# Segmented GRU followed by a capacity-limited expert feed-forward layer

A Trainium2 kernel in raw Bass, and a series of changes to it. Each change is traced through the code, then its result is given.

The kernel runs a GRU over 16 segments of four sequences at once, 64 columns per step, for 20 rough steps with fp16 high parts only and then exact steps with high and low parts. The tensor engine forms the gates in PSUM while also filling the input projections `gi`, the scalar engine applies sigmoid and tanh, the gpsimd engine forms z times the held state, and the vector engine forms the candidate's input and the new state. `halves` holds the split state in two alternating buffers, and counting semaphores such as `gates_mm`, `sig_done`, `high_ready`, `state_done` and `last_low_ready` order the engines. A check compares segment ends with the following starts, and afterwards tokens are listed per expert, gathered, sent through two matmuls and scatter-added to the output.

## The inputs

The reference program's inputs, by name, type and shape:

~~~text
x: float32 [4, 512, 512]
cond_2048: float32 [4, 512]
L0_cond_W_ih: float32 [512, 1536]
L0_cond_W_hh: float32 [512, 1536]
L0_cond_b_ih: float32 [1536]
L0_cond_b_hh: float32 [1536]
L0_ffn_Wg: float32 [512, 4]
L0_ffn_bg: float32 [4]
L0_ffn_W1: float32 [4, 512, 2048]
L0_ffn_W2: float32 [4, 2048, 512]
~~~

## The kernel

This version passes the check below. Parts that the changes do not touch are left out, as marked.

~~~python
from contextlib import ExitStack
import numpy as np
import concourse.bass as bass
from concourse import mybir
ALU = mybir.AluOpType
ACT = mybir.ActivationFunctionType
AX = mybir.AxisListType
RMAX = bass.bass_isa.ReduceOp.max
F32 = mybir.dt.float32
F16 = mybir.dt.float16
BF16 = mybir.dt.bfloat16
I32 = mybir.dt.int32
P = 128
SEG = 16
BURN = 8
ROUGH = 20
FILLED = 24
TOL = float(2.0 ** -20)
SCALE_TO = 10
HIDDEN_TO = float(2.0 ** -16)
WHH, STATE, W1, W2, WIH, X0, BIAS, X1 = range(8)
SEARCH_BITS = 3
SEARCH_PASSES = 10
def gru_moe(nc, x, x_t, cond_t, w_ih, w_hh, b_ih, b_hh, wg, bg, w1, w2, hs_rows, out):
    NB, T, D = x.shape
    N = NB * T
    E, _, H = w1.shape
    CAP = N // E
    L = T // SEG
    COLS = NB * SEG
    KD = D // P
    KH = H // P
    NT = N // P
    NG = CAP // P
    ROW = D + E
    GCOLS = 512
    NC_ = N // GCOLS
    STEPS_C = GCOLS // COLS
    NCAND = 2 ** SEARCH_BITS
    GI_RING = 3
    assert 2 * COLS == P and KD == 4 and NC_ == 4 and STEPS_C == BURN == 8 and NG == 4 and E == 4
    with ExitStack() as ctx:
        def sb(name, shape, dt=F32):
            return ctx.enter_context(nc.sbuf_tensor(name, shape, dt))
        def sem(name):
            return ctx.enter_context(nc.semaphore(name))
        ps = ctx.enter_context(nc.psum_tensor("ps", [P, 8, 512], F32))
# ... lines 48 to 52 left out
        CHUNK_GI = 3 * KD * GCOLS
        gi_rz = big[:, :].bitcast(F16).rearrange("p (n j q) -> p n j q", n=NC_, j=KD)[:, :, :, 0:4 * GCOLS].rearrange(
            "p n j (i g c) -> p n j i g c", i=2, g=2)
        WM = KD * H
# ... lines 57 to 62 left out
        def take(n):
            later[0] += n
            return big[:, later[0] - n:later[0]]
# ... lines 66 to 72 left out
        CHUNKS, CHUNK = 4, WM // 4
# ... lines 74 to 82 left out
        HID_RING = 4
# ... lines 84 to 86 left out
        gone = [KD * 3 * D]
        def gru_tmp(n):
            gone[0] += n
            return wa[:, gone[0] - n:gone[0]]
        rz = gru_tmp(2 * KD * COLS).rearrange("p (j g c) -> p j g c", j=KD, g=2)
        rn = gru_tmp(KD * COLS).rearrange("p (j c) -> p j c", j=KD)
        cand_in = gru_tmp(KD * COLS).rearrange("p (j c) -> p j c", j=KD)
        cand = gru_tmp(KD * COLS).rearrange("p (j c) -> p j c", j=KD)
        zh = gru_tmp(KD * COLS).rearrange("p (j c) -> p j c", j=KD)
        wz = sb("wz", [P, KD, COLS])
        zh_s = zh[:, :, :].rearrange("p j (b s) -> p j b s", s=SEG)
        assert gone[0] <= KD * H
        ocand = sb("ocand", [P, KD, COLS])
        ocand_s = ocand[:, :, :].rearrange("p j (b s) -> p j b s", s=SEG)
        halves = sb("halves", [P, 2, KD, 2, COLS], F16)
        halves_s = halves[:, :, :, :, :].rearrange("p d k i (b s) -> p d k i b s", s=SEG)
        diag = sb("diag", [P, 2, P], BF16)
        carried = sb("carried", [P, 2, KD, COLS])
        gap = wb[:, 0:KD * COLS]
# ... lines 106 to 156 left out
        slot_no = sb("slot_no", [P, CAP], F16)
        tok_id = sb("tok_id", [P, NT], F16)
        idx = sb("idx", [P, NG], I32)
        idx_out = sb("idx_out", [P, NG], I32)
        p_out = sb("p_out", [P, NG])
        turn = sb("turn", [P, KD, P + E])
        turn_ps = ps[:, :, 0:2 * (P + E)].rearrange("p (n b) (k c) -> p n b k c", b=2, k=2)
        gate_ps = ps[:, 0:4, 0:3 * COLS].rearrange("p j (g c) -> p j g c", g=3)
        names = """small_loaded out_init consts_pool consts_dve bias_ready
             gi_mm gi_high gi_low gi_kept diag_ready sig_done wz_done gates_known gi_known x_known wih_high wih_split whh_high x_high x_split peak_ready peak_known chain whh_ready zh_done warmed high_ready state_done low_ready last_low_ready gates_mm rn_done
            candin_ready tanh_done ocand_done start_saved check_a worst_ready worst_mm flag_ready
            gru_over turned probs_in rows_copied rows_stored steps_made exp_in exp_done
            above_ready turn_ready shares_added chunk_peaks total_mm masks_ready eq_mm sel_ready pos_mm pos_ready slots_ready list_mm idx_ready
            gathered tok_turned tokT_ready ffn1_mm hid_ready ffn2_mm y_ready scattered latched w_peak w_peak_all w_scaled w_high w_low prep hid_made hid_high y_scaled tok_high
            tables sp_waited pool_waited dve_waited pe_waited act_waited pool_consts""".split()
        S = {name: sem(name) for name in names}
        S["stage_loaded"] = [sem(f"stage_loaded_{c}") for c in range(4)]
        S["wih_loaded"] = [sem(f"wih_loaded_{g}") for g in range(3)]
        S["whh_loaded"] = [sem(f"whh_loaded_{k}") for k in range(KD)]
# ... lines 176 to 178 left out
        wih_src = w_ih.rearrange("(k p) m -> p k m", p=P)
        w_src = {W1: w1.rearrange("e (c p) h -> e p c h", p=P),
                 W2: w2.rearrange("e (c k p) d -> e p c k d", p=P, c=CHUNKS)}
        rows_dst = hs_rows.rearrange("(c n v) d -> v c n d", v=2, c=COLS)
        ROWS_B = 4
        HIGH, LOW = 0, 1
        W2_SPLIT_AT = (4, 6, 8, 10)
        PRODUCTS = ((HIGH, HIGH), (HIGH, LOW), (LOW, HIGH))
        INJECT = 2
        ORDER = ((INJECT, 0, 0), (INJECT, 1, 0), (INJECT, 2, 0), (HIGH, 1, 0), (HIGH, 2, 0), (HIGH, 0, 0),
                 (LOW, 0, 0), (HIGH, 1, 1), (LOW, 1, 0), (HIGH, 2, 1), (INJECT, 3, 0), (HIGH, 0, 1),
                 (HIGH, 1, 2), (LOW, 1, 1), (LOW, 2, 1), (HIGH, 0, 2), (LOW, 0, 1), (HIGH, 0, 3),
                 (LOW, 0, 2), (LOW, 0, 3), (HIGH, 1, 3), (LOW, 1, 3), (LOW, 1, 2), (LOW, 2, 0),
                 (HIGH, 2, 3), (LOW, 2, 2), (LOW, 2, 3), (HIGH, 2, 2), (LOW, 3, 0), (LOW, 3, 3),
                 (HIGH, 3, 3), (LOW, 3, 1), (HIGH, 3, 0), (LOW, 3, 2), (HIGH, 3, 1), (HIGH, 3, 2))
        FILLS = (13, 2, 2, 1)
        FILL_STEP = sum(FILLS)
        GI_MMS = 12 * KD * 3
        assert FILL_STEP * STEPS_C == GI_MMS
        CHUNK_ORDER = (3, 0, 1, 2)
        WHH_PIECES = 3 * KD
        WHH_AT = {5: (0, 1), 6: (2, 3), 7: (4, 5), 8: (6, 7), 13: (8, 9), 14: (10,), 15: (11,)}
        GI_TO = float(2.0 ** -16)
        BIAS_TO = float(2.0 ** -8)
        LOW_BY = "DDDD"
        POOL_LOWS = LOW_BY.count("P")
        TILES = tuple((CHUNK_ORDER[0], m) for m in range(12)) + tuple(
            (c, 4 * g + j) for c in CHUNK_ORDER[1:] for j in range(KD) for g in range(3))
        def rz_count(t):
            return sum(m < 8 for _, m in TILES[:t])
        def split_by(i):
            return 12 + 3 * (i + (i % STEPS_C == STEPS_C - 1)) // 2
        def x_scale(q):
            return scale[:, X1:X1 + 1] if q else scale[:, X0:X0 + 1]
        def made(i):
            return KD * i
        def lows(i):
            return KD * (i - ROUGH)
        MADE_ROUND, STEPS_ROUND = KD * (L + 1), KD * L
        FIRST = BURN + L
        MADE_F, LOWS_F, STEPS_F = made(FIRST), lows(FIRST), KD * FIRST
        @block.sync
        def _(sp):
# ... lines 222 to 261 left out
        def _(pe):
            def bank_free(t):
                if t >= 4:
                    pe.wait_ge(S["gi_kept"], t - 3)
            pe.wait_ge(S["x_loaded"][0], 16)
            for m in range(12):
# ... lines 268 to 270 left out
                for k in range(KD):
                    mm = pe.matmul(ps[:, 4 + m % 4, :], wih_sb[:, k, m * P:(m + 1) * P], x_first[:, k, :],
                                   start=(k == 0), stop=(k == KD - 1))
                mm.then_inc(S["gi_mm"], 1)
            def fill(first, last):
                for n in range(first, last):
# ... lines 277 to 281 left out
                    if left == 0:
                        if n % GI_MMS == 0:
                            pe.wait_ge(S["wih_split"], KD)
                            pe.wait_ge(S["x_split"], KD * (q + 1))
                        bank_free(tile)
                    mm = pe.matmul(ps[:, 4 + tile % 4, :], wih_parts[:, w, k, m * P:(m + 1) * P],
                                   x_parts[:, q, t, k, :], start=(left == 0), stop=(left == KD * 3 - 1))
                    if left == KD * 3 - 1:
                        mm.then_inc(S["gi_mm"], 1)
            def unit(h, j, k, src, products, stop):
                for w in products:
                    for g in range(3):
                        mm = pe.matmul(gate_ps[:, j, g, :], whh_parts[:, k, w, (4 * g + j) * P:(4 * g + j + 1) * P],
                                       halves[:, src, k, h, :], start=False,
                                       stop=(stop and w == products[-1]), skip_group_check=True)
                if stop:
                    mm.then_inc(S["gates_mm"], 1)
            def inject(j, c, cols, parts, steps):
                pe.wait_ge(S["rn_done"], steps + j + 1)
                for part in parts:
                    pe.matmul(gate_ps[:, j, 0:2, :], diag[:, 1 if c in (1, 2) else 0, :], gi_rz[:, c, j, part, :, cols],
                              start=(part == HIGH), stop=False, skip_group_check=True)
            def place(i):
                return (i // STEPS_C + CHUNK_ORDER[0]) % NC_, slice(i % STEPS_C * COLS, (i % STEPS_C + 1) * COLS)
            def gates_rough(src, i):
                n = FILL_STEP * i
                for k in range(KD):
                    fill(n + sum(FILLS[:k]), n + sum(FILLS[:k + 1]))
                    if k == 0 and i % STEPS_C == 0:
                        pe.wait_ge(S["gi_high"], 8 * (i // STEPS_C) + 8)
                    pe.wait_ge(S["high_ready"], made(i) + k + 1)
                    for j in range(KD):
                        if k == 0:
                            inject(j, *place(i), (HIGH,), KD * i)
                        unit(HIGH, j, k, src, (HIGH,), k == KD - 1)
# ... lines 317 to 347 left out
            def run(base, low_base, steps):
                for c in range(NC_):
                    with pe.Fori(0, STEPS_C // 2) as i:
                        for u in range(2):
                            done = KD * STEPS_C * c + 4 * u
                            gates(u, c, bass.ds(2 * COLS * i + u * COLS, COLS), base + 8 * i + done,
                                  low_base + 8 * i + done, steps + 8 * i + done)
            def any_apart(count):
                pe.wait_ge(S["worst_ready"], count)
                pe.matmul(ps[0:1, 4, 0:1], worst[:, 2:3], ones[:, 0:1], start=True, stop=True).then_inc(S["worst_mm"], 1)
# ... lines 358 to 370 left out
            def states_of(n, k):
                return hs[:, k, 2 * n + 1:2 * n + 3, :].rearrange("p l c -> p (l c)")
# ... lines 373 to 404 left out
            def token_list(e):
                for n in range(NT):
                    pe.wait_ge(S["slots_ready"], NT * e + n + 1)
                    for g in range(NG):
                        mm = pe.matmul(ps[:, 6, g:g + 1], slots[:, n, g * P:(g + 1) * P], tok_id[:, n:n + 1],
                                       start=(n == 0 and g == 0), stop=(n == NT - 1), skip_group_check=True)
                mm.then_inc(S["list_mm"], 1)
            def turn_tokens(e):
                pe.wait_ge(S["gathered"], 16 * NG * e + 16 * NG)
                for g in range(NG):
                    for k in range(KD):
                        mm = pe.transpose(ps[:, 4 + g, k * P:(k + 1) * P], tokrow[:, g, k * P:(k + 1) * P],
                                          ident[:, :])
                    mm.then_inc(S["tok_turned"], 1)
# ... lines 419 to 450 left out
        def _(act):
# ... lines 452 to 459 left out
            act.wait_ge(S["bias_ready"], 1)
            def wih_high(k):
                act.activation(wih_parts[:, HIGH, k, :], wih_sb[:, k, :], ACT.Copy,
                               scale=scale[:, WIH:WIH + 1]).then_inc(S["wih_high"], 1)
            def whh_high(k):
                act.activation(whh_parts[:, k, HIGH, :], whh_sb[:, k, :], ACT.Copy,
                               scale=scale[:, WHH:WHH + 1]).then_inc(S["whh_high"], 1)
            def x_high(q, k):
                if q > 0 and k == 0:
                    act.wait_ge(S["x_split"], KD * q)
                act.activation(x_parts[:, q, HIGH, k, :], xT[:, q + 1, k, :], ACT.Copy,
                               scale=x_scale(q)).then_inc(S["x_high"], 1)
            def keep_tile(t, q, sc, g_sc):
                c, m = TILES[t]
                act.wait_ge(S["gi_mm"], t + 1)
                if m < 8:
                    if rz_count(t) >= GI_RING:
                        act.wait_ge(S["gi_low"], rz_count(t) - GI_RING + 1)
                    act.activation(gi_full[:, rz_count(t) % GI_RING, :], ps[:, 4 + t % 4, :], ACT.Identity,
                                   bias=bias_gi[:, q, m:m + 1], scale=sc).then_inc(S["gi_kept"], 1)
                else:
                    act.activation(gi[:, c, m % 4, 2, :], ps[:, 4 + t % 4, :], ACT.Identity, bias=bsum_g[:, m:m + 1],
                                   scale=g_sc).then_inc(S["gi_kept"], 1)
            def first_tile(m):
                keep_tile(m, 0, gi_scale[:, 0:1], gates_scale[:, 0:1])
                if m < 8:
                    act.wait_ge(S["gi_kept"], m + 1)
                    rz_high(m)
            def rz_high(t):
                c, m = TILES[t]
                act.activation(gi_rz[:, c, m % 4, HIGH, m // 4, :], gi_full[:, rz_count(t) % GI_RING, :], ACT.Copy
                               ).then_inc(S["gi_high"], 1)
            def tile(t):
                q = 1 if TILES[t][0] in (1, 2) else 0
                keep_tile(t, q, GI_TO, un_gi[:, q:q + 1])
            act.wait_ge(S["x_known"], 1)
            for m in range(4):
                first_tile(m)
# ... lines 498 to 505 left out
            first_tile(6)
            act.wait_ge(S["gates_known"], 1)
            whh_high(0)
            first_tile(7)
            whh_high(1)
            whh_high(2)
            first_tile(8)
            whh_high(3)
            for m in range(9, 12):
                first_tile(m)
            def step(base):
                def sig(j):
                    act.wait_ge(S["gates_mm"], base + j + 1)
                    act.activation(rz[:, j, :, :], gate_ps[:, j, 0:2, :], ACT.Sigmoid,
                                   scale=un_gates[:, 0:1]).then_inc(S["sig_done"], 1)
                def kept_of(j):
                    act.wait_ge(S["sig_done"], base + j + 1)
                    act.activation(wz[:, j, :], rz[:, j, 1, :], ACT.Identity, bias=scale[:, STATE:STATE + 1],
                                   scale=neg_scale[:, 0:1]).then_inc(S["wz_done"], 1)
                def tanh(j):
                    act.wait_ge(S["candin_ready"], base + j + 1)
                    act.activation(cand[:, j, :], cand_in[:, j, :], ACT.Tanh,
                                   scale=un_gates[:, 0:1]).then_inc(S["tanh_done"], 1)
                for f, j in ((sig, 0), (sig, 1), (kept_of, 0), (sig, 2), (tanh, 0), (kept_of, 1), (tanh, 1), (sig, 3),
                             (kept_of, 2), (tanh, 2), (kept_of, 3), (tanh, 3)):
                    f(j)
            act.wait_ge(S["gi_known"], 1)
            for i in range(FIRST + L):
                step(KD * i)
                if i == 2 * STEPS_C:
                    act.wait_ge(S["whh_ready"], WHH_PIECES)
                if i >= FILLED:
                    continue
                for t in range(12 + 3 * i // 2, 12 + 3 * (i + 1) // 2):
# ... lines 540 to 542 left out
            def run(steps, n):
                with act.Fori(0, n // 2) as i:
                    for u in range(2):
                        step(steps + 8 * i + 4 * u)
# ... lines 547 to 563 left out
            def w_high(which, c, order):
                if c == 0:
                    act.wait_ge(S["w_scaled"], order + 1)
                act.activation(w_parts[which][:, HIGH, c * CHUNK:(c + 1) * CHUNK], stage[:, c * CHUNK:(c + 1) * CHUNK],
                               ACT.Copy, scale=scale[:, which:which + 1]).then_inc(S["w_high"], 1)
            def tokens_high(e):
                for g in range(NG):
                    act.wait_ge(S["tok_turned"], NG * e + g + 1)
                    act.copy(tokT[:, HIGH, :, g * P:(g + 1) * P],
                             ps[:, 4 + g, :].rearrange("p (k c) -> p k c", k=KD)).then_inc(S["tok_high"], 1)
            def hidden(e):
                for m in range(KH):
# ... lines 576 to 578 left out
                    act.activation(hid_full[:, m % HID_RING, :], ps[:, m % 2, :], ACT.Gelu,
                                   scale=un_hid_in[:, 0:1]).then_inc(S["hid_made"], 1)
                    act.wait_ge(S["hid_made"], KH * e + m + 1)
                    act.activation(hid[:, HIGH, m, :], hid_full[:, m % HID_RING, :], ACT.Copy,
                                   scale=hid_scale[:, 0:1]).then_inc(S["hid_high"], 1)
                    if m in W2_SPLIT_AT:
                        w_high(W2, W2_SPLIT_AT.index(m), 2 * e + 1)
# ... lines 586 to 595 left out
        def _(pool):
# ... lines 597 to 622 left out
            pool.affine_select(out=earlier[:, :, :], in_=earlier[:, :, :], compare_op=ALU.is_ge, fill=1.0, base=0,
                               pattern=[[-1, E], [1, E]], channel_multiplier=0).then_inc(S["consts_pool"], 1)
            pool.wait_ge(S["peak_ready"], 1)
            pool.partition_all_reduce(peak_all[:, WIH:BIAS + 1], peak[:, WIH:BIAS + 1], P, RMAX).then_inc(S["peak_known"], 1)
            pool.wait_ge(S["peak_ready"], 2)
            pool.partition_all_reduce(peak_all[:, 0:2], peak[:, 0:2], P, RMAX).then_inc(S["peak_known"], 1)
            pool.wait_ge(S["peak_ready"], 3)
            pool.partition_all_reduce(peak_all[:, X1:X1 + 1], peak[:, X1:X1 + 1], P, RMAX).then_inc(S["peak_known"], 1)
            pool.wait_ge(S["consts_dve"], 1)
            pool.tensor_tensor(warm[:, :], ones[:, 0:1], ones[:, 0:1], ALU.mult).then_inc(S["warmed"], 1)
            def step(before, after, dst, base, low):
                def carry(j):
                    pool.wait_ge(S["sig_done"], base + (j + 1))
                    if not isinstance(base, int):
                        pool.sem_inc(S["pool_waited"], 1)
                    pool.tensor_tensor(zh[:, j, :], rz[:, j, 1, :], before(j), ALU.mult).then_inc(S["zh_done"], 1)
                def low_part(j):
                    pool.wait_ge(S["state_done"], base + (j + 1 - KD * (ROUGH - 1)))
                    if not isinstance(base, int):
                        pool.sem_inc(S["pool_waited"], 1)
                    pool.tensor_tensor(halves[:, dst, j, LOW, :], after(j), halves[:, dst, j, HIGH, :], ALU.subtract
                                       ).then_inc(S["low_ready"], 1 + (KD - POOL_LOWS if j == POOL_LOWS - 1 else 0))
# ... lines 645 to 649 left out
            def held(i):
                if i < ROUGH:
                    return lambda j: halves[:, i % 2, j, HIGH, :]
                if i < FIRST:
                    return lambda j: carried[:, i % 2, j, :]
                return lambda j: hs[:, j, i - FIRST, :]
            def kept(l):
                return lambda j: hs[:, j, bass.ds(l, 1), :].rearrange("p o c -> p (o c)")
            for i in range(FIRST + L):
                step(held(i), held(i + 1), 1 - i % 2, KD * i, i >= ROUGH - 1)
            def run(steps):
                with pool.Fori(0, L // 2) as i:
                    for u in range(2):
                        step(kept(2 * i + u), kept(2 * i + (u + 1)), 1 - u, steps + 8 * i + 4 * u, True)
# ... lines 664 to 673 left out
            def gather(e):
                pool.wait_ge(S["idx_ready"], e + 1)
                pool.sem_inc(S["pool_waited"], 1)
                for g in range(NG):
                    pool.indirect_dma_start(
                        out=tokrow[:, g, :], out_offset=None, in_=hs_rows,
                        in_offset=bass.IndirectOffsetOnAxis(ap=idx[:, g:g + 1], axis=0)).then_inc(S["gathered"], 16)
            def scatter(e, g):
                pool.wait_ge(S["y_ready"], NG * e + g + 1)
                pool.sem_inc(S["pool_waited"], 1)
                pool.indirect_dma_start(
                    out=out.rearrange("b t d -> (b t) d"),
                    out_offset=bass.IndirectOffsetOnAxis(ap=idx_out[:, g:g + 1], axis=0),
                    in_=y[:, g, :], in_offset=None, compute_op=ALU.add).then_inc(S["scattered"], 16)
            def peak_of(which, order):
                pool.wait_ge(S["w_peak"], order + 1)
                pool.sem_inc(S["pool_waited"], 1)
                pool.partition_all_reduce(peak_all[:, which:which + 1], peak[:, which:which + 1], P, RMAX
                                          ).then_inc(S["w_peak_all"], 1)
# ... lines 693 to 710 left out
        def _(dve):
# ... lines 712 to 715 left out
            dve.memset(selp[:, :, 0:NT], 0.0)
            dve.memset(halves[:, 0, :, :, :], 0.0).then_inc(S["high_ready"], KD)
            dve.sem_inc(S["rn_done"], KD)
            for i in range(SEARCH_PASSES):
# ... lines 720 to 730 left out
            def link(ins):
                link_n[0] += 1
                ins.then_inc(S["chain"], 1)
                dve.wait_ge(S["chain"], link_n[0])
            def pow2(cols):
                link(dve.tensor_scalar(peak_all[:, cols], peak_all[:, cols], 1e-30, None, ALU.max))
# ... lines 737 to 743 left out
            dve.tensor_reduce(chunk_peak[:, 3:4], x_first, AX.XY, ALU.max, apply_absolute_value=True
                              ).then_inc(S["chain"], 1)
            for g in range(3):
                dve.wait_ge(S["wih_loaded"][g], 16)
                dve.tensor_reduce(chunk_peak[:, g:g + 1], wih_sb[:, :, g * D:(g + 1) * D], AX.XY, ALU.max,
                                  apply_absolute_value=True).then_inc(S["chain"], 1)
            link_n[0] += 4
            dve.wait_ge(S["consts_pool"], 1)
# ... lines 752 to 759 left out
            dve.tensor_reduce(peak[:, STATE:STATE + 1], h0[:, :, :], AX.XY, ALU.max, apply_absolute_value=True)
            dve.wait_ge(S["peak_known"], 1)
            link(dve.tensor_scalar(peak_all[:, WIH:WIH + 1], peak_all[:, WIH:WIH + 1], 1e-30, None, ALU.max))
            link(dve.reciprocal(bias_room[:, :], peak_all[:, WIH:WIH + 1]))
# ... lines 764 to 767 left out
            def gi_scales(q):
                link(dve.scalar_tensor_tensor(gi_scale[:, q:q + 1], scale[:, WIH:WIH + 1], GI_TO,
                                              scale[:, X0 if q == 0 else X1:(X0 if q == 0 else X1) + 1],
                                              ALU.mult, ALU.mult))
                link(dve.tensor_scalar(bias_gi[:, q, :], bsum[:, 0:8], gi_scale[:, q:q + 1], None, ALU.mult))
            gi_scales(0)
            dve.sem_inc(S["x_known"], 1)
            def rz_high(t):
                c, m = TILES[t]
                dve.wait_ge(S["gi_kept"], t + 1)
                dve.tensor_copy(gi_rz[:, c, m % 4, HIGH, m // 4, :], gi_full[:, rz_count(t) % GI_RING, :]
                                ).then_inc(S["gi_high"], 1)
            def rz_low(t):
                c, m = TILES[t]
                dve.wait_ge(S["gi_high"], rz_count(t + 1))
                dve.tensor_tensor(gi_rz[:, c, m % 4, LOW, m // 4, :], gi_full[:, rz_count(t) % GI_RING, :],
                                  gi_rz[:, c, m % 4, HIGH, m // 4, :], ALU.subtract).then_inc(S["gi_low"], 1)
            for m in range(4):
                rz_low(m)
            def wih_low(k):
                dve.wait_ge(S["wih_high"], k + 1)
                dve.scalar_tensor_tensor(wih_parts[:, LOW, k, :], wih_sb[:, k, :], scale[:, WIH:WIH + 1],
                                         wih_parts[:, HIGH, k, :], ALU.mult, ALU.subtract).then_inc(S["wih_split"], 1)
            def x_low(qk):
                q, k = qk
                dve.wait_ge(S["x_high"], KD * q + k + 1)
                dve.scalar_tensor_tensor(x_parts[:, q, LOW, k, :], xT[:, q + 1, k, :],
                                         x_scale(q),
                                         x_parts[:, q, HIGH, k, :], ALU.mult, ALU.subtract).then_inc(S["x_split"], 1)
            for k in range(KD):
                dve.wait_ge(S["whh_loaded"][k], 16)
                ins = dve.tensor_reduce(chunk_peak[:, k:k + 1], whh_sb[:, k, :], AX.X, ALU.max, apply_absolute_value=True)
                if k < KD - 1:
                    wih_low(k)
                if k in (1, 2):
                    rz_low(3 + k)
            link(ins)
# ... lines 805 to 808 left out
            rz_low(6)
            dve.wait_ge(S["peak_known"], 2)
            pow2(slice(WHH, STATE + 1))
            dve.tensor_tensor(un_gates[:, :], unscale[:, WHH:WHH + 1], unscale[:, STATE:STATE + 1], ALU.mult)
# ... lines 813 to 824 left out
            dve.sem_inc(S["peak_ready"], 1)
            dve.wait_ge(S["peak_known"], 3)
            link(dve.tensor_tensor(peak_all[:, X1:X1 + 1], peak_all[:, X1:X1 + 1], bias_room[:, :], ALU.max))
            pow2(slice(X1, X1 + 1))
# ... lines 829 to 837 left out
            def whh_low(n):
                k, g = divmod(n, 3)
                cols = slice(g * D, (g + 1) * D)
                dve.wait_ge(S["whh_high"], k + 1)
                dve.scalar_tensor_tensor(whh_parts[:, k, LOW, cols], whh_sb[:, k, cols], scale[:, WHH:WHH + 1],
                                         whh_parts[:, k, HIGH, cols], ALU.mult, ALU.subtract).then_inc(S["whh_ready"], 1)
            def step(gi_n, after, src, base, low, moved=False, between=()):
                dst = 1 - src
# ... lines 846 to 849 left out
                else:
                    old = lambda a, j: a[:, j, :]
                    ocand_, zh_ = ocand, zh
                    high_of = lambda j: halves[:, dst, j, HIGH, :]
                def reset(j):
                    dve.wait_ge(S["sig_done"], base + j + 1)
                    dve.scalar_tensor_tensor(rn[:, j, :], gate_ps[:, j, 2, :], bhn_s[:, j:j + 1], rz[:, j, 0, :],
                                             ALU.add, ALU.mult).then_inc(S["rn_done"], 1)
                def candidate_in(j):
                    dve.wait_ge(S["rn_done"], base + (KD + j + 1))
                    dve.tensor_tensor(cand_in[:, j, :], rn[:, j, :], gi_n(j), ALU.add).then_inc(S["candin_ready"], 1)
                def one_less_z(j):
                    dve.wait_ge(S["tanh_done"], base + j + 1)
                    dve.wait_ge(S["wz_done"], base + j + 1)
                    dve.tensor_tensor(ocand[:, j, :], wz[:, j, :], cand[:, j, :], ALU.mult).then_inc(S["ocand_done"], 1)
                def blend(j):
                    dve.wait_ge(S["zh_done"], base + j + 1)
                    dve.wait_ge(S["ocand_done"], base + j + 1)
                    dve.tensor_tensor(high_of(j), old(ocand_, j), old(zh_, j), ALU.add).then_inc(S["high_ready"], 1)
                def keep_state(j):
                    dve.tensor_tensor(after(j), old(ocand_, j), old(zh_, j), ALU.add).then_inc(S["state_done"], 1)
                def first_column(after_too):
                    if after_too:
                        link(dve.tensor_scalar(hs_s[:, :, 0, :, 0:1], h0[:, :, :].unsqueeze(3),
                                               scale[:, STATE:STATE + 1], None, ALU.mult))
                    link(dve.tensor_scalar(halves_s[:, dst, :, HIGH, :, 0:1], h0[:, :, :].unsqueeze(3),
                                           scale[:, STATE:STATE + 1], None, ALU.mult))
                def other_work(j):
                    for f, n in between:
                        f(n)
                def low_part(j):
                    dve.wait_ge(S["state_done"], base + (j + 1 - KD * (ROUGH - 1)))
                    whole = hs[:, j, 0, :] if moved else after(j)
                    dve.tensor_tensor(halves[:, dst, j, LOW, :], whole, halves[:, dst, j, HIGH, :], ALU.subtract
                                      ).then_inc(S["last_low_ready"], 1 + (POOL_LOWS if j == KD - 1 else 0))
                exact = ((reset, 0), (candidate_in, 0), (reset, 1), (candidate_in, 1), (reset, 2),
                         (one_less_z, 0), (candidate_in, 2), (blend, 0), (keep_state, 0), (one_less_z, 1),
                         (low_part, 0), (blend, 1), (reset, 3), (candidate_in, 3), (one_less_z, 2),
                         (keep_state, 1), (blend, 2), (low_part, 1), (one_less_z, 3), (keep_state, 2), (blend, 3),
                         (keep_state, 3), (low_part, 2), (low_part, 3))
                rough = ((reset, 0), (candidate_in, 0), (reset, 1), (candidate_in, 1), (one_less_z, 0), (reset, 2),
                         (blend, 0), (candidate_in, 2), (one_less_z, 1), (reset, 3), (blend, 1), (candidate_in, 3),
                         (one_less_z, 2), (blend, 2), (one_less_z, 3), (blend, 3), (other_work, 0))
                for n, (f, j) in enumerate(exact if low else rough):
                    f(j)
                    if moved and n == 0:
                        first_column(low)
                if low:
                    other_work(0)
            def shift(count, ends, starts, starts_all):
                for k in range(KD):
                    ins = dve.tensor_copy(starts(k), ends(k))
                ins.then_inc(S["start_saved"], 1)
                dve.wait_ge(S["start_saved"], 3 * count + 1)
                dve.tensor_copy(halves[:, 0, :, HIGH, :], starts_all).then_inc(S["start_saved"], 1)
                dve.wait_ge(S["start_saved"], 3 * count + 2)
                dve.sem_inc(S["high_ready"], KD)
                dve.tensor_tensor(halves[:, 0, :, LOW, :], starts_all, halves[:, 0, :, HIGH, :],
                                  ALU.subtract).then_inc(S["start_saved"], 1)
                dve.wait_ge(S["start_saved"], 3 * count + 3)
                dve.sem_inc(S["low_ready"], KD)
                dve.sem_inc(S["last_low_ready"], KD)
            def next_start(count):
                shift(count, lambda k: hs_s[:, k, L, :, 0:SEG - 1], lambda k: hs_s[:, k, 0, :, 1:SEG],
                      hs[:, :, 0, :])
            for i in range(FIRST + L):
# ... lines 916 to 918 left out
                if s == 0 and i <= FILLED:
                    dve.wait_ge(S["gi_kept"], 12 * (q + 1))
                if moved and i == FIRST - 1:
                    after = lambda j: hs_s[:, j, 0, :, 1:SEG]
                elif i < FIRST:
                    after = lambda j, i=i: carried[:, (i + 1) % 2, j, :]
                else:
                    after = lambda j, i=i: hs[:, j, i - FIRST + 1, :]
                between = []
                if i < FILLED:
                    for t in range(split_by(i - 1), split_by(i)):
                        if TILES[t][1] < 8:
                            between += [(rz_high, t), (rz_low, t)]
                if 1 <= s <= KD and q < 2:
                    between.append((x_low, (q + 1, s - 1)))
                for n in WHH_AT.get(i, ()):
                    between.append((whh_low, n))
                step(lambda j, c=c, cols=cols: gi[:, c, j, 2, cols], after, i % 2, KD * i, i >= ROUGH - 1, moved, between)
            def run(steps):
                with dve.Fori(0, NC_) as c:
                    with dve.Fori(0, STEPS_C // 2) as i:
                        for u in range(2):
                            slot = STEPS_C * c + 2 * i + (u + 1)
                            step(lambda j, u=u: gi[:, bass.ds(c, 1), j, 2, bass.ds(2 * COLS * i + u * COLS, COLS)
                                                   ].rearrange("p o c -> p (o c)"),
                                 lambda j, slot=slot: hs[:, j, bass.ds(slot, 1), :].rearrange(
                                     "p k o c -> p (k o) c" if isinstance(j, slice) else "p o c -> p (o c)"),
                                 u, steps + KD * STEPS_C * c + 8 * i + 4 * u, True)
            def check(count):
                if POOL_LOWS:
                    dve.wait_ge(S["low_ready"], count * MADE_ROUND + (LOWS_F + MADE_ROUND))
                dve.wait_ge(S["state_done"], count * STEPS_ROUND + (STEPS_F + STEPS_ROUND - KD * (ROUGH - 1)))
                for k in range(KD):
                    dve.tensor_tensor(gap_s[:, k, :, 0:SEG - 1], hs_s[:, k, L, :, 0:SEG - 1], hs_s[:, k, 0, :, 1:SEG],
                                      ALU.subtract)
                dve.tensor_reduce(worst[:, 1:2], hs[:, :, L, :], AX.XY, ALU.max, apply_absolute_value=True
                                  ).then_inc(S["check_a"], 2)
                dve.wait_ge(S["check_a"], 4 * count + 2)
                dve.tensor_reduce(worst[:, 0:1], gap_s[:, :, :, 0:SEG - 1], AX.XYZ, ALU.max, apply_absolute_value=True
                                  ).then_inc(S["check_a"], 1)
                dve.wait_ge(S["check_a"], 4 * count + 3)
                dve.scalar_tensor_tensor(worst[:, 2:3], worst[:, 1:2], TOL, worst[:, 0:1],
                                         ALU.mult, ALU.is_lt).then_inc(S["worst_ready"], 1)
                next_start(count)
                dve.wait_ge(S["worst_mm"], count + 1)
                dve.tensor_copy(flag[0:1, bass.ds(count, 1)], ps[0:1, 4, 0:1]).then_inc(S["check_a"], 1)
                dve.wait_ge(S["check_a"], 4 * count + 4)
                dve.sem_inc(S["dve_waited"], 1)
            check(0)
# ... lines 968 to 977 left out
            PREPS = 4
            def find_peak(which, order):
                for c in range(CHUNKS):
                    chunk_max(which, c, order)
                whole_max(which, order)
            def chunk_max(which, c, order):
                dve.wait_ge(S["stage_loaded"][c], 16 * order + 16)
                dve.tensor_reduce(chunk_peak[:, c:c + 1], stage[:, c * CHUNK:(c + 1) * CHUNK], AX.X, ALU.max,
                                  apply_absolute_value=True).then_inc(S["chunk_peaks"], 1)
            def whole_max(which, order):
                dve.wait_ge(S["chunk_peaks"], CHUNKS * order + CHUNKS)
                dve.tensor_reduce(peak[:, which:which + 1], chunk_peak[:, :], AX.X, ALU.max).then_inc(S["w_peak"], 1)
            def set_scale(which, order):
# ... lines 991 to 999 left out
                dve.tensor_scalar(unscale[:, col].bitcast(I32), unscale[:, col].bitcast(I32),
                                  -float(SCALE_TO << 23), None, ALU.add).then_inc(S["prep"], 1)
                dve.wait_ge(S["prep"], PREPS * order + 3)
            def w1_scales(order):
                dve.tensor_tensor(un_hid_in[:, :], unscale[:, W1:W1 + 1], unscale[:, STATE:STATE + 1], ALU.mult)
                dve.scalar_tensor_tensor(hid_scale[:, :], scale[:, W1:W1 + 1], HIDDEN_TO, scale[:, STATE:STATE + 1],
                                         ALU.mult, ALU.mult).then_inc(S["prep"], 1)
                dve.wait_ge(S["prep"], PREPS * order + 4)
                dve.sem_inc(S["w_scaled"], 1)
            def w2_scales(order):
                dve.scalar_tensor_tensor(un_y[:, :], un_hid_in[:, :], 1.0 / HIDDEN_TO, unscale[:, W2:W2 + 1],
                                         ALU.mult, ALU.mult).then_inc(S["prep"], 1)
                dve.wait_ge(S["prep"], PREPS * order + 4)
                dve.sem_inc(S["w_scaled"], 1)
            def w_low(which, c, order):
                dve.wait_ge(S["w_high"], CHUNKS * order + c + 1)
                cols = slice(c * CHUNK, (c + 1) * CHUNK)
                dve.scalar_tensor_tensor(w_parts[which][:, LOW, cols], stage[:, cols], scale[:, which:which + 1],
                                         w_parts[which][:, HIGH, cols], ALU.mult, ALU.subtract).then_inc(S["w_low"], 2)
# ... lines 1019 to 1026 left out
            for n in range(NT):
                dve.wait_ge(S["turned"], n + 1)
                dve.tensor_reduce(lg[:, n, :], turn_ps[:, n % 4, :, :, P:P + E].rearrange("p b k e -> p e b k"), AX.XY,
                                  ALU.add).then_inc(S["shares_added"], 1)
                if n % 4 == 3 and n < NT - 1:
                    chunk_max(W1, n // 4, 0)
# ... lines 1033 to 1096 left out
            def one_hot(e, blocks):
                for n in blocks:
                    dve.tensor_scalar(slots[:, n, :], slot_no[:, :], pos[:, bass.ds(e, 1), n:n + 1].rearrange("p o n -> p (o n)"),
                                      None, ALU.is_equal).then_inc(S["slots_ready"], 1)
            def make_idx(e):
                dve.wait_ge(S["list_mm"], e + 1)
                dve.tensor_copy(idx[:, :], ps[:, 6, 0:NG]).then_inc(S["idx_ready"], 1)
            def tokens_low(e):
                for g in range(NG):
                    dve.wait_ge(S["tok_high"], NG * e + g + 1)
                    dve.tensor_tensor(tokT[:, LOW, :, g * P:(g + 1) * P],
                                      ps[:, 4 + g, :].rearrange("p (k c) -> p k c", k=KD),
                                      tokT[:, HIGH, :, g * P:(g + 1) * P], ALU.subtract).then_inc(S["tokT_ready"], 1)
            def latch(e):
                dve.tensor_copy(idx_out[:, :], idx[:, :])
                dve.tensor_copy(p_out[:, :], tokrow[:, :, bass.ds(D + e, 1)].rearrange("p g o -> p (g o)")
                                ).then_inc(S["latched"], 1)
                dve.wait_ge(S["latched"], e + 1)
            def hidden_low(e, m):
                dve.wait_ge(S["hid_high"], KH * e + m + 1)
                dve.scalar_tensor_tensor(hid[:, LOW, m, :], hid_full[:, m % HID_RING, :], hid_scale[:, 0:1],
                                         hid[:, HIGH, m, :], ALU.mult, ALU.subtract).then_inc(S["hid_ready"], 1)
            def weigh(e, g):
                dve.wait_ge(S["ffn2_mm"], NG * e + g + 1)
                dve.tensor_scalar(y[:, g, :], ps[:, 2 + g % 2, :], un_y[:, 0:1], p_out[:, g:g + 1],
                                  ALU.mult, ALU.mult).then_inc(S["y_ready"], 1)
# ... lines 1123 to 1178 left out
def kernel(**inputs):
# ... lines 1180 to 1183 left out
    for name, a in laid_out(inputs).items():
        a = np.ascontiguousarray(a)
        arrays[f"in_{name}"] = a
        args.append(nc.dram_tensor(f"in_{name}", a.shape, mybir.dt.from_np(a.dtype), kind="ExternalInput").ap())
    shape = inputs['x'].shape
    experts = inputs['L0_ffn_Wg'].shape[1]
    hs_rows = nc.dram_tensor("hs_rows", (shape[0] * shape[1], shape[2] + experts), F32, kind="Internal").ap()
    out = nc.dram_tensor("out_0", shape, F32, kind="ExternalOutput").ap()
# ... lines 1192 to 1195 left out
~~~

## The check

Each version is built for the chip and then run in the instruction-level simulator with its race detector on. The run must end, and the outputs must be finite and agree with the reference within bounds. A version can fail by a data race (a PSUM bank conflict among them), a semaphore race, a deadlock, NaN or inf, wrong values, a read of memory that it has not written, or a refusal by the build. The simulator fills memory that was never written with NaN and refuses most reads of bytes that still belong to an earlier tile.

## Change 1, to the kernel above

~~~diff
--- before.py
+++ after.py
@@ -865,9 +865,11 @@
                 def blend(j):
                     dve.wait_ge(S["zh_done"], base + j + 1)
                     dve.wait_ge(S["ocand_done"], base + j + 1)
-                    dve.tensor_tensor(high_of(j), old(ocand_, j), old(zh_, j), ALU.add).then_inc(S["high_ready"], 1)
+                    dve.scalar_tensor_tensor(high_of(j), old(ocand_, j), neg_scale[:, 0:1], old(zh_, j),
+                                             ALU.mult, ALU.add).then_inc(S["high_ready"], 1)
                 def keep_state(j):
-                    dve.tensor_tensor(after(j), old(ocand_, j), old(zh_, j), ALU.add).then_inc(S["state_done"], 1)
+                    dve.scalar_tensor_tensor(after(j), old(ocand_, j), neg_scale[:, 0:1], old(zh_, j),
+                                             ALU.mult, ALU.add).then_inc(S["state_done"], 1)
                 def first_column(after_too):
                     if after_too:
                         link(dve.tensor_scalar(hs_s[:, :, 0, :, 0:1], h0[:, :, :].unsqueeze(3),
~~~

In blend and keep_state the plain add of ocand and zh becomes a multiply of ocand by neg_scale followed by the add of zh. Two things are to be checked: whether high_of(j) and after(j) receive the candidate term with the state scale applied once and with the right sign, and whether neg_scale is written and visible to the vector engine before the first blend reads it.

`kept_of` forms wz with `bias=scale[:, STATE:STATE + 1]` and `scale=neg_scale[:, 0:1]`. With S for the state scale and neg_scale its negative, wz is S(1 - z), and `one_less_z` makes ocand = S(1 - z) times cand. zh is z times the held state, which already carries S once: `first_column` writes h0 times `scale[:, STATE:STATE + 1]`. So ocand plus zh is the complete scaled update. The diff multiplies ocand by -S again, and both `high_of(j)` and `after(j)` receive -S * S(1 - z) * cand + zh: the sign is turned and S is applied twice.

`kept_of(0)` reads neg_scale on the scalar engine before it raises wz_done; `one_less_z(0)` waits for wz_done and raises ocand_done, and `blend(0)` waits for that. The vector engine thus reads neg_scale after an earlier reader has used it, so visibility holds.

The fault is arithmetic. The wrong high parts feed the next step's gates, and the wrong states become the token rows, so the output disagrees with the reference.

Verdict: it gives wrong values.

Result: the version gave wrong values.

~~~text
output 0 (4, 512, 512): relative error 7.284e+01 (under 2e-2 is asked for); farthest at (1, 26, 142): 356.66717529296875 for -1.6694235801696777
~~~

## Change 2, to the kernel above

~~~diff
--- before.py
+++ after.py
@@ -884,9 +884,9 @@
                                       ).then_inc(S["last_low_ready"], 1 + (POOL_LOWS if j == KD - 1 else 0))
                 exact = ((reset, 0), (candidate_in, 0), (reset, 1), (candidate_in, 1), (reset, 2),
                          (one_less_z, 0), (candidate_in, 2), (blend, 0), (keep_state, 0), (one_less_z, 1),
-                         (low_part, 0), (blend, 1), (reset, 3), (candidate_in, 3), (one_less_z, 2),
-                         (keep_state, 1), (blend, 2), (low_part, 1), (one_less_z, 3), (keep_state, 2), (blend, 3),
-                         (keep_state, 3), (low_part, 2), (low_part, 3))
+                         (reset, 3), (blend, 1), (candidate_in, 3), (one_less_z, 2), (keep_state, 1), (blend, 2),
+                         (one_less_z, 3), (keep_state, 2), (blend, 3), (keep_state, 3), (low_part, 2),
+                         (low_part, 3))
                 rough = ((reset, 0), (candidate_in, 0), (reset, 1), (candidate_in, 1), (one_less_z, 0), (reset, 2),
                          (blend, 0), (candidate_in, 2), (one_less_z, 1), (reset, 3), (blend, 1), (candidate_in, 3),
                          (one_less_z, 2), (blend, 2), (one_less_z, 3), (blend, 3), (other_work, 0))
~~~

The vector engine's exact order loses low_part for j = 0 and 1, and reset(3) moves ahead of blend(1). Two things are to be checked: whether the sig_done wait of the earlier reset(3) can be met by work that does not depend on later vector instructions, and whether every LOW part of halves is written each exact step with last_low_ready advancing by KD.

`reset(3)` waits for sig_done at base + 4. On the scalar queue sig(3) follows tanh(1), whose candin_ready count comes from candidate_in(1), ahead of reset(3) in `exact`. sig(3) otherwise needs gates_mm, and `inject` waits for `steps + j + 1` in rn_done, which the preset of KD makes the preceding step's resets. Nothing later on the vector queue is needed, so the move holds.

`LOW_BY = "DDDD"` makes POOL_LOWS 0, so each vector `low_part` adds 1 to last_low_ready. With only j = 2 and 3 left, an exact step adds 2, and parts 0 and 1 go unwritten. The consumer's base, `lows(i)`, is `KD * (i - ROUGH)`, and `run` passes `low_base + 8 * i + done` for two steps: four counts per step.

Step 19 is the first exact one on the vector engine. It leaves 2 where step 20's four low parts are counts 1 to 4. ORDER gives gate 0 all four LOW units, so gates_mm stays at 80. sig(0) waits for 81, reset(0) waits for sig_done 81, and the next low_part stands behind that reset.

Verdict: it deadlocks.

Result: the version deadlocked.

~~~text
DeadlockException: Deadlock detected!
simulate(): machine quiescent with 69 timeline(s) still parked — deadlock:
  core 0 I-14429: parked on SemWait { wait: SyncWait { sync_type: semaphore, id: 130, ant_name: Some("gates_mm"), wait_mode: sem_ge_imm, wait_value: Some(81), wait_reg: None }, receive_overhead_ns: 8 }
  core 0 I-14431: parked on DeviceAcquire { device: Engine { engine: Activation, component: WAIT_STAGE }, role: OTHER, parts: DeviceParts { mask: 65535, mode: 0 } }
  core 0 I-14433: parked on DeviceAcquire { device: Engine { engine: Activation, component: WAIT_STAGE }, role: OTHER, parts: DeviceParts { mask: 65535, mode: 0 } }
  core 0 I-14435: parked on DeviceAcquire { device: Engine { engine: Activation, component: WAIT_STAGE }, role: OTHER, parts: DeviceParts { mask: 65535, mode: 0 } }
[cut]
~~~

## Change 3, to the kernel above

~~~diff
--- before.py
+++ after.py
@@ -93,7 +93,6 @@
         cand_in = gru_tmp(KD * COLS).rearrange("p (j c) -> p j c", j=KD)
         cand = gru_tmp(KD * COLS).rearrange("p (j c) -> p j c", j=KD)
         zh = gru_tmp(KD * COLS).rearrange("p (j c) -> p j c", j=KD)
-        wz = sb("wz", [P, KD, COLS])
         zh_s = zh[:, :, :].rearrange("p j (b s) -> p j b s", s=SEG)
         assert gone[0] <= KD * H
         ocand = sb("ocand", [P, KD, COLS])
@@ -163,7 +162,7 @@
         turn_ps = ps[:, :, 0:2 * (P + E)].rearrange("p (n b) (k c) -> p n b k c", b=2, k=2)
         gate_ps = ps[:, 0:4, 0:3 * COLS].rearrange("p j (g c) -> p j g c", g=3)
         names = """small_loaded out_init consts_pool consts_dve bias_ready
-             gi_mm gi_high gi_low gi_kept diag_ready sig_done wz_done gates_known gi_known x_known wih_high wih_split whh_high x_high x_split peak_ready peak_known chain whh_ready zh_done warmed high_ready state_done low_ready last_low_ready gates_mm rn_done
+             gi_mm gi_high gi_low gi_kept diag_ready sig_done gates_known gi_known x_known wih_high wih_split whh_high x_high x_split peak_ready peak_known chain whh_ready zh_done warmed high_ready state_done low_ready last_low_ready gates_mm rn_done
             candin_ready tanh_done ocand_done start_saved check_a worst_ready worst_mm flag_ready
             gru_over turned probs_in rows_copied rows_stored steps_made exp_in exp_done
             above_ready turn_ready shares_added chunk_peaks total_mm masks_ready eq_mm sel_ready pos_mm pos_ready slots_ready list_mm idx_ready
@@ -200,7 +199,7 @@
         WHH_AT = {5: (0, 1), 6: (2, 3), 7: (4, 5), 8: (6, 7), 13: (8, 9), 14: (10,), 15: (11,)}
         GI_TO = float(2.0 ** -16)
         BIAS_TO = float(2.0 ** -8)
-        LOW_BY = "DDDD"
+        LOW_BY = "PPDD"
         POOL_LOWS = LOW_BY.count("P")
         TILES = tuple((CHUNK_ORDER[0], m) for m in range(12)) + tuple(
             (c, 4 * g + j) for c in CHUNK_ORDER[1:] for j in range(KD) for g in range(3))
@@ -518,16 +517,11 @@
                     act.wait_ge(S["gates_mm"], base + j + 1)
                     act.activation(rz[:, j, :, :], gate_ps[:, j, 0:2, :], ACT.Sigmoid,
                                    scale=un_gates[:, 0:1]).then_inc(S["sig_done"], 1)
-                def kept_of(j):
-                    act.wait_ge(S["sig_done"], base + j + 1)
-                    act.activation(wz[:, j, :], rz[:, j, 1, :], ACT.Identity, bias=scale[:, STATE:STATE + 1],
-                                   scale=neg_scale[:, 0:1]).then_inc(S["wz_done"], 1)
                 def tanh(j):
                     act.wait_ge(S["candin_ready"], base + j + 1)
                     act.activation(cand[:, j, :], cand_in[:, j, :], ACT.Tanh,
                                    scale=un_gates[:, 0:1]).then_inc(S["tanh_done"], 1)
-                for f, j in ((sig, 0), (sig, 1), (kept_of, 0), (sig, 2), (tanh, 0), (kept_of, 1), (tanh, 1), (sig, 3),
-                             (kept_of, 2), (tanh, 2), (kept_of, 3), (tanh, 3)):
+                for f, j in ((sig, 0), (sig, 1), (sig, 2), (tanh, 0), (tanh, 1), (sig, 3), (tanh, 2), (tanh, 3)):
                     f(j)
             act.wait_ge(S["gi_known"], 1)
             for i in range(FIRST + L):
@@ -860,14 +854,16 @@
                     dve.tensor_tensor(cand_in[:, j, :], rn[:, j, :], gi_n(j), ALU.add).then_inc(S["candin_ready"], 1)
                 def one_less_z(j):
                     dve.wait_ge(S["tanh_done"], base + j + 1)
-                    dve.wait_ge(S["wz_done"], base + j + 1)
-                    dve.tensor_tensor(ocand[:, j, :], wz[:, j, :], cand[:, j, :], ALU.mult).then_inc(S["ocand_done"], 1)
+                    dve.scalar_tensor_tensor(ocand[:, j, :], rz[:, j, 1, :], -1.0, cand[:, j, :],
+                                             ALU.add, ALU.mult).then_inc(S["ocand_done"], 1)
                 def blend(j):
                     dve.wait_ge(S["zh_done"], base + j + 1)
                     dve.wait_ge(S["ocand_done"], base + j + 1)
-                    dve.tensor_tensor(high_of(j), old(ocand_, j), old(zh_, j), ALU.add).then_inc(S["high_ready"], 1)
+                    dve.scalar_tensor_tensor(high_of(j), old(ocand_, j), neg_scale[:, 0:1], old(zh_, j),
+                                             ALU.mult, ALU.add).then_inc(S["high_ready"], 1)
                 def keep_state(j):
-                    dve.tensor_tensor(after(j), old(ocand_, j), old(zh_, j), ALU.add).then_inc(S["state_done"], 1)
+                    dve.scalar_tensor_tensor(after(j), old(ocand_, j), neg_scale[:, 0:1], old(zh_, j),
+                                             ALU.mult, ALU.add).then_inc(S["state_done"], 1)
                 def first_column(after_too):
                     if after_too:
                         link(dve.tensor_scalar(hs_s[:, :, 0, :, 0:1], h0[:, :, :].unsqueeze(3),
@@ -884,9 +880,9 @@
                                       ).then_inc(S["last_low_ready"], 1 + (POOL_LOWS if j == KD - 1 else 0))
                 exact = ((reset, 0), (candidate_in, 0), (reset, 1), (candidate_in, 1), (reset, 2),
                          (one_less_z, 0), (candidate_in, 2), (blend, 0), (keep_state, 0), (one_less_z, 1),
-                         (low_part, 0), (blend, 1), (reset, 3), (candidate_in, 3), (one_less_z, 2),
-                         (keep_state, 1), (blend, 2), (low_part, 1), (one_less_z, 3), (keep_state, 2), (blend, 3),
-                         (keep_state, 3), (low_part, 2), (low_part, 3))
+                         (reset, 3), (blend, 1), (candidate_in, 3), (one_less_z, 2), (keep_state, 1), (blend, 2),
+                         (one_less_z, 3), (keep_state, 2), (blend, 3), (keep_state, 3), (low_part, 2),
+                         (low_part, 3))
                 rough = ((reset, 0), (candidate_in, 0), (reset, 1), (candidate_in, 1), (one_less_z, 0), (reset, 2),
                          (blend, 0), (candidate_in, 2), (one_less_z, 1), (reset, 3), (blend, 1), (candidate_in, 3),
                          (one_less_z, 2), (blend, 2), (one_less_z, 3), (blend, 3), (other_work, 0))
~~~

The wz buffer and kept_of go, one_less_z forms (z − 1) times cand, blend and keep_state multiply it by neg_scale, and the gpsimd engine takes the first two low parts. Two things are to be checked: whether the new state keeps its sign and a single state scale, and whether low_ready and last_low_ready each advance by KD per exact step with every LOW part of halves written once.

`rz[:, j, 1, :]` is z, so `one_less_z` now gives ocand = (z - 1) * cand with no scale. neg_scale is -S, as the removed wz = S - S * z shows. `blend` and `keep_state` then form -S(z - 1) * cand + zh = S(1 - z) * cand + z * (S * h): right sign, one S. reset(j) has waited for sig_done ahead of one_less_z(j) in both orders, so z is there. The next sig(j) needs high parts that `blend` writes after ocand_done, so z is not overwritten early.

`LOW_BY = "PPDD"` gives POOL_LOWS = 2. The gpsimd `low_part` adds 1 for j = 0 and 1 + (4 - 2) = 3 for j = 1; the vector one adds 1 for j = 2 and 1 + 2 = 3 for j = 3. Each semaphore gains 4, and each LOW part has one writer, since `exact` keeps only j = 2 and 3. The gpsimd write waits for its own step's state_done, which `keep_state(j)` raises after `blend(j)` and after that step's gates, so the HIGH part is there and the tensor engine's reads of that buffer in the step before are past. `check(0)` asks for 80 + 132 = 212 in low_ready, which is 53 exact steps, 19 to 71, times 4.

The earlier reset(3) needs sig(3), which follows tanh(1), fed by candidate_in(1) ahead of it, so no circle arises.

Verdict: it passes the check.

Result: the version passed the check.

## Change 4, to the kernel above

~~~diff
--- before.py
+++ after.py
@@ -200,7 +200,7 @@
         WHH_AT = {5: (0, 1), 6: (2, 3), 7: (4, 5), 8: (6, 7), 13: (8, 9), 14: (10,), 15: (11,)}
         GI_TO = float(2.0 ** -16)
         BIAS_TO = float(2.0 ** -8)
-        LOW_BY = "DDDD"
+        LOW_BY = "PPDD"
         POOL_LOWS = LOW_BY.count("P")
         TILES = tuple((CHUNK_ORDER[0], m) for m in range(12)) + tuple(
             (c, 4 * g + j) for c in CHUNK_ORDER[1:] for j in range(KD) for g in range(3))
~~~

LOW_BY changes from "DDDD" to "PPDD", which raises POOL_LOWS to two and leaves the vector engine's exact order as it was. Two things are to be checked: whether each LOW part of halves has one writer per exact step, and whether low_ready and last_low_ready advance per step by the amounts their waits assume.

Step 19 is the first exact step: base is 76, so `base + (j + 1 - KD * (ROUGH - 1))` is 1 for j = 0. The gpsimd `low_part(0)`, now its share under "PPDD", waits for state_done 1 and writes `halves[:, dst, j, LOW, :]` with dst = 1 - 19 % 2 = 0. The vector `exact` still lists (low_part, 0) and (low_part, 1); its `low_part(0)` waits for the same count and writes the same buffer, dst = 1 - src = 0.

`keep_state(0)` raises state_done to 1 and releases both. On the vector queue (one_less_z, 1) and (low_part, 0) follow it, so the gpsimd wait covers keep_state(0) but not that later write. Neither waits for the other: two unordered writes of one part. Both subtract the same operands into the same bytes.

low_ready gains 1 + 3 = 4 per step, as `check` assumes. last_low_ready gains 1 + 1 + 1 + 3 = 6 where `lows(i)` advances by 4, a second fault that releases later steps early. The race stands in step 19, before those counts are used.

Verdict: it fails with a data race.

Result: the version failed with a data race.

~~~text
RaceCondition: Single-core race (core 0)
WRITE(halves) without proper synchronization with prior op WRITE(halves) which is DVE instruction #528, but this WRITE is only synchronized with DVE instructions through #526.
Prior Instruction I-18301 : DVE TensorTensor wait:S[state_done]>=1 out=[dt.float16@halves_set+64:[[1024, 128], [1, 64]]] in=[dt.float32@carried_set:[[512, 128], [1, 64]], dt.float16@halves_set:[[1024, 128], [1, 64]]] op=AluOpType.subtract  update:S[last_low_ready]++1
Current Instruction I-16264 :  PL TensorTensor wait:S[state_done]>=1 out=[dt.float16@halves_set+64:[[1024, 128], [1, 64]]] in=[dt.float32@carried_set:[[512, 128], [1, 64]], dt.float16@halves_set:[[1024, 128], [1, 64]]] op=AluOpType.subtract  update:S[low_ready]++1
~~~
